# A change to a kernel

A Trainium2 kernel in raw Bass. Each change is traced through the code before it is run; then its result is given, and at the end why.

## The inputs

The reference program's inputs, by name, type and shape:

~~~text
x: float32 [8, 256, 128]
ctx_1024: float32 [8, 256, 128]
L0_attn_W_dkv: float32 [128, 32]
L0_attn_W_uk: float32 [32, 512]
L0_attn_W_uv: float32 [32, 512]
L0_attn_W_dq: float32 [128, 64]
L0_attn_W_uq: float32 [64, 512]
L0_attn_W_qr: float32 [64, 256]
L0_attn_W_kr: float32 [128, 32]
L0_attn_W_out: float32 [512, 128]
L0_attn_idx_wq: float32 [128, 256]
L0_attn_idx_wk: float32 [128, 64]
L0_attn_idx_w: float32 [4]
L0_attn_raw_delta: float32 [16]
L0_ffn_gate_w: float32 [8, 128]
L0_ffn_w1: float32 [8, 128, 512]
L0_ffn_b1: float32 [8, 512]
L0_ffn_w2: float32 [8, 512, 128]
L0_ffn_b2: float32 [8, 128]
~~~

## The kernel

This version passes the check below. Parts that the changes do not touch are left out, as marked.

~~~python
from contextlib import ExitStack
import numpy as np
import concourse.bass as bass
from concourse import mybir
from concourse.mybir import EngineType
ALU = mybir.AluOpType
ACT = mybir.ActivationFunctionType
F32 = mybir.dt.float32
BF16 = mybir.dt.bfloat16
U32 = mybir.dt.uint32
F32R = mybir.dt.float32r
I32 = mybir.dt.int32
AX = mybir.AxisListType.X
NB, L, DM = 8, 256, 128
NH, CKV, DR, DH, CQ = 8, 32, 32, 64, 64
WIN, FAR = 64, 32
NIH = 4
RH, RD = 16, 8
NE, FF = 8, 512
# ... lines 20 to 24 left out
SCALE = (DH + DR) ** -0.5
EPS = 1e-5
TAKEN = -3.4e38
NS = 20
SCORES_AT = (5.5, 6, 7, 8, 9.5, 10.5, 11.5, 12.5)
LEAD_A, LEAD_C, LEAD_D = 2, 2, 4
# ... lines 31 to 47 left out
def plan():
    at, free = {}, [(step, s) for step in range(2, NB) for s in TILE_SLOTS] + [(NB, s) for s in END_SLOTS]
# ... lines 50 to 55 left out
    gather, first, second, third = {}, {}, {}, {}
    for n in range(DENSE):
        g = GROUP_OF[n]
        if g < ALONE:
            step, s = ends[g]
# ... lines 61 to 65 left out
def constants():
# ... lines 67 to 81 left out
    two = lambda a, b: np.stack([a, b], 3).reshape(128, -1)
# ... lines 83 to 94 left out
    scale = base[None, None, :] ** (t[..., None] / 512.0)
# ... lines 96 to 121 left out
class Sig:
    def __init__(self, sem, per, lead=0):
        self.sem, self.per, self.lead = sem, per, lead
    def at(self, n, k):
        return (n + self.lead) * self.per + k
class Own:
    def __init__(self, eng, sig):
        self.eng, self.sig, self.n, self.k = eng, sig, 0, 0
    def batch(self, s, n):
        self.n = n
        if s < 0:
            assert self.k in (0, self.sig.per), (self.sig.sem.name, self.k, self.sig.per)
            self.k = 0
    def did(self, ins):
        ins.then_inc(self.sig.sem, 1)
        self.k += 1
        return self.k
    def wait(self, k):
        self.eng.wait_ge(self.sig.sem, self.sig.at(self.n, k))
# ... lines 141 to 146 left out
        self.first, self.last = (isinstance(n, int) and n == k for k in (0, NB - 1))
# ... lines 148 to 152 left out
def build(nc, io, out):
    ctx = ExitStack()
    with ctx:
        sb = lambda name, shape, dt=F32: ctx.enter_context(nc.sbuf_tensor(name, shape, dt))
        pb = lambda name: ctx.enter_context(nc.psum_tensor(name, [128, 512], F32))
        def sig(name, per, lead=0):
            return Sig(ctx.enter_context(nc.semaphore(name)), per, lead)
        con = constants()
        cat, parts = {}, []
        at = 0
# ... lines 163 to 173 left out
        C = lambda name, rows=128: cst[0:rows, cat[name][0]:cat[name][1]]
# ... lines 175 to 180 left out
        wuqT = early_s[:, 576:832].rearrange("p (a c) -> p a c", c=CQ)
        wukvT = early_s[:, 832:1088].rearrange("p (a c) -> p a c", c=CKV)
        wout = early_s[:, 1088:1600].rearrange("p (a c) -> p a c", c=DM)
        wqr = early_s[0:CQ, 1600:1856]
# ... lines 185 to 187 left out
        absq = early_w[0:CQ, 1536:1792]
        wdq, wdqT = early_w[:, 1792:1856], early_w[0:CQ, 1856:1984]
        wq_all = sb("wq_all", [128, 512])
        wvo = sb("wvo", [64, 4, DM])
        dl = sb("dl", [128, 6, 17])
        rot_c, rot_s = sb("rot_c", [128, 3, 2, 32]), sb("rot_s", [128, 3, 2, 32])
        rank_t = sb("rank_t", [96, FAR])
        rank_u = sb("rank_u", [96, FAR])
# ... lines 196 to 204 left out
        qn = sb("qn", [128, 2, NH, 128])
        pa, pr = sb("pa", [128, 2, 256]), sb("pr", [128, 2, 256])
# ... lines 207 to 209 left out
        ktab = sb("ktab", [128, 2, 96])
        kdn = sb("kdn", [128, 2, 128])
        ktop, krest = sb("ktop", [128, 192]), sb("krest", [128, 192])
        kspl = sb("kspl", [128, 2, 2, 96], F32R)
        kstk = sb("kstk", [128, 2, 2, 96], F32R)
        high = sb("high", [128, 1], U32)
# ... lines 216 to 233 left out
        r1, r2, rkn = (sb(n, [128, 2, DM]) for n in ("r1", "r2", "rkn"))
# ... lines 235 to 244 left out
        before, ones = sb("before", [128, 128], BF16), sb("ones", [128, 128], BF16)
# ... lines 246 to 248 left out
        flag, upto, row0 = sb("flag", [128, most]), sb("upto", [128, most]), sb("row0", [128, NE])
# ... lines 250 to 260 left out
        bG, bS = pb("bG"), pb("bS")
        bM = pb("bM")
        TURNED, LATENT, WEIGHED = 0, 256, 384
        bW = [pb("bW0"), pb("bW1")]
        bC = pb("bC")
        bH = pb("bH")
        bR = pb("bR")
        d_weights, d_out_weights, d_delta, d_late, d_tables = (
            sig(n, 0) for n in ("d_weights", "d_out_weights", "d_delta", "d_late", "d_tables"))
# ... lines 270 to 274 left out
        w_full, w_free = sig("w_full", 7), sig("w_free", 7)
        s_prep = sig("s_prep", 14)
        s_rot, s_sin, s_dl = (sig(n, 1) for n in ("s_rot", "s_sin", "s_dl"))
        s_zero = sig("s_zero", 1)
        s_pass = sig("s_pass", 0)
        a_full = sig("a_full", 15, 2)
        a_free = sig("a_free", 15, 2)
# ... lines 282 to 287 stand in the diff
        g_kv, g_q = sig("g_kv", 1, 1), sig("g_q", 2, 1)
        g_spl, g_top = sig("g_spl", 5, 1), sig("g_top", 1, 1)
        o_ready = sig("o_ready", 6, 2)
        g_full = sig("g_full", 12, 2)
# ... lines 292 to 331 left out
        def first_bank(g, t):
            return bH if g < ALONE else (bH, bG)[t % 2]
        def program(stage_a, stage_b, stage_c, stage_d, tile_list, tile, collect, summed, means, normed, dense, dense_end):
            listed = {GROUPS[g][0][-1] + 2: g for g in range(len(GROUPS))}
            for step in range(-2, NB + 1):
                def batch(k):
                    n = step + k
                    return Inst(n, n % 2, n // 2) if 0 <= n < NB else None
                for s in range(NS):
                    def run(f, at_, k, lead, low=0):
                        for own, i in ((at_ + lead, batch(k)), (at_ + lead - NS, batch(k + 1))):
                            if i is not None and own >= low:
                                if own == low:
                                    f(low - 1, i)
                                f(own, i)
# ... lines 347 to 363 stand in the diff
                        tile(*TILE_AT[step, s + 0.5], 0)
                        tile(*TILE_AT[step, s + 0.5], 1)
                    if (step, s) in GATHER_AT:
                        collect(GATHER_AT[step, s])
                    if (step, s) in SUM_AT:
                        summed(SUM_AT[step, s])
                    if (step, s) in MEAN_AT:
                        means(MEAN_AT[step, s])
                    if (step, s) in NORM_AT:
                        normed(NORM_AT[step, s])
# ... lines 374 to 392 left out
        def _(sp):
            for s_ in d_put + d_out:
                sp.sem_inc(s_.sem, s_.per * s_.lead)
# ... lines 396 to 409 left out
            load(d_out_weights, OUT_WEIGHTS, (
                (wqr[:, :], io["W_qr"]), (wout[:, :, :], io["W_out"].rearrange("(c p) n -> p c n", p=128)),
            ))
            sp.dma_start(xn[:, 0, :, :], io["x"][0].rearrange("(t p) d -> p t d", p=128)).then_inc(d_x[0].sem, 16)
            load(d_late, LATE, (
# ... lines 415 to 417 left out
            load(d_tables, TABLES, (
                (cst[:, at_[1]:], con_dram[:, at_[1]:]),
                (idxw[:, :], io["idx_w"].rearrange("(o n) -> o n", o=1).broadcast_to([128, NIH])),
            ))
            def stage_a(s, i):
                if s == 2 and not i.last:
                    q = 1 - i.par
                    sp.wait_ge(a_full.sem, a_full.at(i.n - 1, 1))
                    sp.dma_start(xn[:, q, :, :], io["x"][i.n + 1].rearrange("(t p) d -> p t d", p=128)).then_inc(d_x[q].sem, 16)
                if s == 13:
                    row = slots_dram[i.par]
                    put = row[0:128 * FAR].rearrange("(p j) -> p j", j=FAR)
                    sp.wait_ge(a_slot.sem, a_slot.at(i.n, 2))
                    sp.dma_start(put, ja[:, :]).then_inc(d_put[i.par].sem, 16)
                    put = row[128 * FAR:].rearrange("(p j) -> p j", j=FAR)
                    sp.dma_start(put, jb[:, :]).then_inc(d_put[i.par].sem, 16)
                    sp.wait_ge(d_put[i.par].sem, d_put[i.par].at(i.half, 32))
                    sp.wait_ge(o_ready.sem, o_ready.at(i.n - 1, 6))
                    sp.dma_start(sidx[:, :], row.rearrange("(o n) -> o n", o=1).broadcast_to([128, (L - WIN) * FAR])).then_inc(d_idx[i.par].sem, 16)
            def stage_b(s, i):
                if s == 2:
# ... lines 439 to 445 stand in the diff
                            m = min(4, n - r)
                            sp.dma_start(xs_dram[g][128 * r:128 * (r + m), :].rearrange("(p r) d -> p (r d)", p=128),
                                         zt[:, 0:128 * m]).then_inc(d_clear.sem, 16)
            def stage_c(s, i):
# ... lines 450 to 510 left out
            program(stage_a, stage_b, stage_c, stage_d, tile_list, tile, collect, summed, means, normed, dense, dense_end)
# ... lines 512 to 514 left out
        def _(pool):
            for s_ in (own_ga, g_kv, g_q, g_spl, own_gc, r_k, r_q, r_v):
                pool.sem_inc(s_.sem, s_.per * s_.lead)
            nc.gpsimd.memset(kdn[:, :, 32:96], 0.0).then_inc(s_zero.sem, 1)
            nc.gpsimd.memset(cnm[:, :, :, :], 0.0).then_inc(s_zero.sem, 1)
# ... lines 520 to 526 stand in the diff
            hv = lambda ap: ap.rearrange("p (h a d) -> p h a d", a=2, d=16)
            def stage_a(s, i):
                oa.batch(s, i.n)
                if s == 6:
                    pool.wait_ge(a_soft.sem, a_soft.at(i.n, 3))
                    pool.wait_ge(a_full.sem, a_full.at(i.n - 1, 11))
                    pool.wait_ge(g_spl.sem, g_spl.at(i.n - 1, 5))
                    a = oa.did(TT(ktab[:, :, 32:64], kr[:, :, :], ka[:, :, :], ALU.add))
                    b = oa.did(TT(ktab[:, :, 64:80], kr[:, :, 16:32], ka[:, :, 16:32], ALU.add))
                    b = oa.did(TT(ktab[:, :, 80:96], kr[:, :, 0:16], ka[:, :, 0:16], ALU.add))
                    c = oa.did(nc.gpsimd.tensor_copy(kdn[:, :, 0:32], ktab[:, :, 0:32]))
                    oa.wait(b)
                    d = oa.did(TT(kg1[:, :, :], ktab[:, :, 32:64], rot_c[:, 2, :, :], ALU.mult))
                    e = oa.did(TT(kg2[:, :, :], ktab[:, :, 64:96], rot_s[:, 2, :, :], ALU.mult))
                    oa.wait(e)
# ... lines 542 to 547 stand in the diff
                    oa.wait(a)
                    n4 = hv(pr[:, t, :])
                    pool.wait_ge(g_q.sem, g_q.at(i.n, t))
                    for kind in range(2):
                        if kind == 1:
                            oa.wait(oa.k)
                        c4 = hv(rot_c[:, kind, t, :]).broadcast_to([128, NH, 2, 16])
                        s4 = hv(rot_s[:, kind, t, :]).broadcast_to([128, NH, 2, 16])
                        a = oa.did(TT(hv(g1[:, :]), n4, c4, ALU.mult))
                        for h in range(2):
                            b = oa.did(TT(hv(g2[:, :])[:, :, h, :], n4[:, :, 1 - h, :], s4[:, :, h, :], ALU.mult))
                        oa.wait(b)
                        u, v = (g[:, :].rearrange("p (h d) -> p h d", d=32) for g in (g1, g2))
                        if kind == 0:
                            oa.did(TT(qn[:, t, :, 32:64], u, v, ALU.add))
                            oa.did(TT(qn[:, t, :, 64:96], u, v, ALU.add))
                        else:
                            TT(qn[:, t, :, 96:128], u, v, ALU.add).then_inc(g_q.sem, 1)
                if s == 11:
                    pool.wait_ge(g_kv.sem, g_kv.at(i.n, 1))
                    pool.wait_ge(g_full.sem, g_full.at(i.n - 2, 12))
                    table = ktab[:, :, :].rearrange("p t c -> p (t c)")
                    pool.wait_ge(g_top.sem, g_top.at(i.n, 1))
                    TT(krest[:, :], table, ktop[:, :], ALU.subtract).then_inc(g_spl.sem, 1)
                    pool.wait_ge(g_spl.sem, g_spl.at(i.n, 1))
                    two = lambda ap: ap.rearrange("p (t c) -> p t c", t=2)
                    nc.gpsimd.tensor_copy(kspl[:, i.par, 0, :], ktop[:, 0:96]).then_inc(g_spl.sem, 1)
                    nc.gpsimd.tensor_copy(kspl[:, i.par, 1, :], krest[:, 0:96]).then_inc(g_spl.sem, 1)
                    pool.wait_ge(g_spl.sem, g_spl.at(i.n, 3))
                    nc.gpsimd.tensor_copy(kstk[0:64, i.par, :, :], two(ktop[0:64, :])).then_inc(g_spl.sem, 1)
                    pool.wait_ge(g_spl.sem, g_spl.at(i.n, 4))
                    nc.gpsimd.tensor_copy(kstk[64:128, i.par, :, :], two(krest[0:64, :])).then_inc(g_spl.sem, 1)
                    pool.wait_ge(g_spl.sem, g_spl.at(i.n, 5))
            def stage_b(s, i):
                pass
            def rotate(dst, src, cos, sin, t1, t2, done):
# ... lines 584 to 590 left out
                TT(dst, t1[:, :, :], t2[:, :, :], ALU.add).then_inc(done.sem, 1)
            def stage_c(s, i):
# ... lines 593 to 598 left out
                if s == 0:
                    pool.wait_ge(c_av.sem, c_av.at(i.n - 1, 2))
                    pool.sem_inc(s_pass.sem, 1)
                    heads = lambda ap: ap.rearrange("p t (g v e) -> p t g v e", v=4, e=RD)
                    for v in range(4):
                        nc.gpsimd.tensor_copy(heads(cnm[:, :, v, :])[:, :, :, v, :],
                                              heads(cn[:, i.par, :, :])[:, :, :, v, :]).then_inc(r_v.sem, 1)
# ... lines 606 to 638 left out
            def summed(n):
# ... lines 640 to 645 left out
                gates = v8[:, n, :, 0:2].rearrange("p t (r o) -> p r t o", o=1).broadcast_to([128, 2, 2, DM])
                os_.wait(os_.did(TT(rows, rows, gates, ALU.mult)))
                os_.wait(os_.did(TT(a, rows[:, 0, :, :], rows[:, 1, :, :], ALU.add)))
                TT(a, a, x2[:, n, :, :], ALU.add).then_inc(f_sum.sem, 1)
            def means(n):
                pass
            def normed(n):
                p = n % 2
                pool.wait_ge(f_root.sem, f_root.at(n, 1))
                for t in range(2):
                    nc.gpsimd.tensor_scalar(acc[:, p, t, :], acc[:, p, t, :], fmv[:, t, 0:1], fln[:, 5, t:t + 1],
                                            ALU.subtract, ALU.mult).then_inc(f_ln.sem, 1)
# ... lines 658 to 661 left out
            program(stage_a, stage_b, stage_c, stage_d, tile_list, tile, collect, summed, means, normed, dense, dense_end)
            assert (oa.k, oc.k) == (own_ga.per, own_gc.per), ("own_ga", oa.k, own_ga.per)
        @block.tensor
        def _(pe):
            for s_ in (a_full, g_full, s_full, m_full, c_full, c_av, r_full):
                pe.sem_inc(s_.sem, s_.per * s_.lead)
            MM = nc.tensor.matmul
            ident = C("ident")
            def flip(dst, src, n, lo=0):
                return MM(dst, src, ident[lo:lo + n, lo:lo + n], is_transpose=True, start=True, stop=True)
            pe.wait_ge(d_weights.sem, WEIGHTS)
            for c in range(4):
                last = flip(bG[:, 64 * c:64 * c + 64], wuq[:, 128 * c:128 * c + 128], CQ)
            last.then_inc(w_full.sem, 1)
            for j, w in enumerate((wuk, wuv)):
                for c in range(4):
                    last = flip(bR[:, 32 * (4 * j + c):32 * (4 * j + c) + 32], w[:, 128 * c:128 * c + 128], CKV)
# ... lines 679 to 702 stand in the diff
                    pe.wait_ge(c_ret.sem, c_ret.at(*held["retained"]))
                if "logits" in held:
                    pe.wait_ge(r_lg.sem, r_lg.at(held["logits"], 1))
                if "counts" in held:
# ... lines 707 to 712 left out
            def stage_a(s, i):
                p = i.par
                def bank(u):
                    if u >= 2:
                        pe.wait_ge(a_free.sem, a_free.at(i.n, u - 1))
                    else:
                        pe.wait_ge(a_free.sem, a_free.at(i.n - 1, 14 + u))
                    return bW[(u + p) % 2]
                full = lambda ins: ins.then_inc(a_full.sem, 1)
# ... lines 722 to 733 stand in the diff
                                  start=True, stop=True)
                    full(last)
# ... lines 736 to 741 stand in the diff
                    for c in range(2):
                        for r in range(2):
                            lo = 64 * r
                            last = MM(both[r][:, 128 * c:128 * c + 128], qiT[lo:lo + 64, c, 0:128], kiT[lo:lo + 64, 0:128],
# ... lines 746 to 748 left out
                if s == 4.5:
                    both = bank(5), bank(6)
                    for c in range(2):
                        for r in range(2):
                            lo = 64 * r
                            last = MM(both[r][0:64, 192 * c:192 * c + 192], qiT[lo:lo + 64, c, 128:192], kiT[lo:lo + 64, :],
                                      start=True, stop=True)
# ... lines 756 to 761 stand in the diff
                if s == 6:
                    w = bank(9)
                    for t in range(2):
                        MM(w[:, 64 * t:64 * t + 64], xT[:, 128 * t:128 * t + 128], wkv[:, :], start=True, stop=True)
                    for c in range(6):
# ... lines 767 to 772 stand in the diff
                    for t in range(2):
                        last = flip(w[:, 128 * t:128 * t + 128], kdn[:, t, :], 128)
                    full(last)
                if s in (12, 12.5, 14, 14.5):
                    t = (int(s) - 12) // 2
                    pe.wait_ge(g_q.sem, g_q.at(i.n, t + 1))
                    for hg in [int(2 * s) % 2]:
                        w = bank(11 + 2 * t + hg)
                        for h in range(4):
                            last = flip(w[:, 128 * h:128 * h + 128], qn[:, t, 4 * hg + h, :], 128)
                        full(last)
            def gather(i, tile):
# ... lines 785 to 787 left out
                if g == 0:
                    pe.wait_ge(g_spl.sem, g_spl.at(i.n, 5))
                pe.wait_ge(g_out.sem, g_out.at(i.n, g))
                w = bG
# ... lines 792 to 798 left out
                for n, (table, kt) in enumerate(products):
                    last = MM(w[0:96, :], table, oh[:, pair % 2, kt, SLOTS * (tile % 2):SLOTS * (tile % 2) + SLOTS],
                              start=(n == 0), stop=(n == len(products) - 1))
                last.then_inc(g_full.sem, 1)
            def scores(i, tile):
# ... lines 804 to 810 left out
                if tile < T0:
                    MM(bS[:, o:o + 96], q, kd[:, p, 0:96], start=True, stop=True).then_inc(s_full.sem, 1)
# ... lines 813 to 846 left out
            def stage_b(s, i):
# ... lines 848 to 860 left out
                if 1 <= s <= NT + 1:
                    pe.wait_ge(m_out.sem, m_out.at(i.n, s - 1))
                    pe.sem_inc(s_pass.sem, 1)
# ... lines 864 to 870 left out
            def stage_c(s, i):
# ... lines 872 to 876 left out
                def bank(use):
                    u = C_AT[use]
                    emptied(C_USES[u - 1][0], i.n if u >= 1 else i.n - 1)
                    return bC
                full = lambda ins: ins.then_inc(c_full.sem, 1)
                if s == 0:
                    w = bank("out")
                    pe.wait_ge(m_out.sem, m_out.at(i.n, 17))
                    for t in range(2):
                        for h in range(4):
                            last = MM(w[:, 128 * t:128 * t + 128], ots[:, h, 128 * t:128 * t + 128], wvo[:, h, :],
                                      start=(h == 0), stop=(h == 3))
# ... lines 889 to 894 stand in the diff
                        last = flip(w[:, 128 * g:128 * g + 128], rks[:, t, g, :, :].rearrange("p a d -> p (a d)"), 128)
                    full(last)
                if s == -1:
                    w = bank("state")
                    full(MM(w[:, 0:128], rkn[:, 0, :], cn[:, p, 0, :], start=True, stop=True))
# ... lines 900 to 903 left out
                if s in (9, 14):
# ... lines 905 to 909 left out
                    if t == 1:
                        MM(bR[:, o:o + 128], st[:, :], qT[:, :], start=True, stop=True, skip_group_check=True)
                    held["retained"] = (i.n, t + 1)
                    for v in range(4):
                        for g in range(4):
                            last = MM(bR[32 * g:32 * g + 32, o:o + 128], cnm[:, t, v, 32 * g:32 * g + 32],
# ... lines 916 to 942 left out
            def stage_d(s, i):
# ... lines 944 to 950 left out
                if s == 2 and i.n != DENSE:
# ... lines 952 to 957 left out
                    MM(bR[:, 32:40], ones[:, :], hot[:, 1, :], start=False, stop=True, skip_group_check=True).then_inc(r_full.sem, 1)
# ... lines 959 to 974 left out
            def first(g, k):
# ... lines 976 to 1016 left out
            def dense(e):
                if e < NE:
                    t = TILES + e
                    pe.wait_ge(d_wt[t % NW].sem, d_wt[t % NW].at(t // NW, 16))
                    for half in range(2):
# ... lines 1022 to 1026 left out
                        for f in range(2):
                            lo = 256 * half + 128 * f
                            last = MM(w[:, 256 * f:256 * f + 256], wt[:, t % NW, lo:lo + 128], x2T[:, :], start=True, stop=True)
                        last.then_inc(e_first.sem, 1)
                if e >= 1:
# ... lines 1032 to 1038 left out
                    for r in range(2):
                        for f in range(4):
                            last = MM(bW[u % 2][:, 128 * r:128 * r + 128], hs[:, u % 2, f, 128 * r:128 * r + 128],
# ... lines 1042 to 1053 left out
            program(stage_a, stage_b, stage_c, stage_d, tile_list, tile, collect, summed, means, normed, dense, dense_end)
        @block.scalar
        def _(act):
            for s_ in (a_free, a_soft, own_aa, s_exp, m_out, c_freeA, c_ret, ln_rs, own_ac, r_ex, own_ad, f_rs):
                act.sem_inc(s_.sem, s_.per * s_.lead)
            AC = nc.scalar.activation
            copy = nc.scalar.copy
            act.wait_ge(d_delta.sem, DELTA)
            AC(dl[:, 1, :], dl[:, 0, :], ACT.Exp, scale=-1.0).then_inc(s_sin.sem, 1)
            act.wait_ge(s_dl.sem, 1)
            AC(dl[:, 4, :], dl[:, 2, :], ACT.Sin).then_inc(s_sin.sem, 1)
            AC(dl[:, 5, :], dl[:, 3, :], ACT.Sin).then_inc(s_sin.sem, 1)
            nc.scalar.preload_act_table_set("natural_log_exp_and_others")
            def empty(k, pairs):
                act.wait_ge(w_full.sem, k)
                for dst, src in pairs:
                    last = copy(dst, src)
                last.then_inc(w_free.sem, 1)
# ... lines 1072 to 1087 stand in the diff
                p = i.par
                full = lambda u: act.wait_ge(a_full.sem, a_full.at(i.n, u + 1))
                free = lambda ins: ins.then_inc(a_free.sem, 1)
                ring = lambda u: bW[(u + p) % 2]
                oa.batch(s, i.n)
# ... lines 1093 to 1104 stand in the diff
                        if r == 0:
                            act.wait_ge(own_va.sem, own_va.at(i.n, 0))
                        free(AC(ra[:, r::2, :], ring(3 + r)[:, 0:256].rearrange("p (c n) -> p c n", c=2), ACT.Relu))
                if s == 4.5:
                    for r in range(2):
                        full(5 + r)
                        free(AC(rb[:, r::2, :], ring(5 + r)[0:64, 0:384].rearrange("p (c n) -> p c n", c=2), ACT.Relu))
                if s in (5, 5.5):
                    for t in [int(2 * s) - 10]:
                        full(7 + t)
                        w = ring(7 + t)
                        act.wait_ge(g_q.sem, g_q.at(i.n - 1, t + 1))
                        act.wait_ge(a_full.sem, a_full.at(i.n, 0))
                        copy(qn[:, t, :, 0:32], w[:, 0:256].rearrange("p (h c) -> p h c", c=32))
                        k = oa.did(AC(pa[:, t, :], w[:, 256:512], ACT.Abs))
                        free(AC(pr[:, t, :], w[:, 256:512], ACT.Relu))
                        oa.wait(k)
                        k = oa.did(AC(pa[:, t, :], pa[:, t, :], ACT.Exp, scale=-1.0))
                        oa.wait(k)
                        AC(pa[:, t, :], pa[:, t, :], ACT.Ln, bias=1.0).then_inc(a_soft.sem, 1)
                if s == 6:
# ... lines 1126 to 1128 left out
                    act.wait_ge(g_spl.sem, g_spl.at(i.n, 0))
                    copy(ktab[:, :, 0:32], kv[:, :, 0:32])
                    act.wait_ge(m_full.sem, m_full.at(i.n - 2, 17))
                    copy(ckw[:, p, :, :], w[0:96, 128:320].rearrange("p (c n) -> p c n", c=6))
                    k = oa.did(AC(ka[:, :, :], kv[:, :, 32:64], ACT.Abs))
                    free(AC(kr[:, :, :], kv[:, :, 32:64], ACT.Relu))
                    oa.wait(k)
# ... lines 1136 to 1141 stand in the diff
                if s in (12, 12.5, 14, 14.5):
                    t = (int(s) - 12) // 2
                    for hg in [int(2 * s) % 2]:
                        u = 11 + 2 * t + hg
                        full(u)
                        dst = qall[:, p, 1024 * t:1024 * t + 1024].rearrange("p (t h) -> p h t", h=NH)[:, 4 * hg:4 * hg + 4, :]
                        free(copy(dst, ring(u)[:, :].rearrange("p (h t) -> p h t", h=4)))
            def stage_b(s, i):
# ... lines 1150 to 1152 left out
                if s == int(s):
                    if s < NT:
# ... lines 1155 to 1157 left out
                        AC(pp[:, s % 2, 0:w], bS[:, 0:w] if s < T0 else pp[:, s % 2, :], ACT.Exp, scale=1.0 if s < T0 else -1.0,
# ... lines 1159 to 1163 left out
                if 1 <= s <= NT + 1:
                    act.wait_ge(m_full.sem, m_full.at(i.n, s))
                    if s <= T0:
                        last = copy(pts[0:96, 0:128], bM[0:96, 0:128])
                    elif s <= NT:
                        last = copy(pts[:, :], bM[:, 0:256])
                    if T0 <= s < NT:
                        last = copy(vgs[:, s % 2, :], bM[:, LATENT:LATENT + 128])
# ... lines 1172 to 1177 left out
            def rsqrt_start(i, k):
# ... lines 1179 to 1181 left out
                AC(lnv[:, 2, :], lnv[:, 1, :], ACT.Exp, scale=-0.5).then_inc(ln_rs.sem, 1)
            def stage_c(s, i):
# ... lines 1184 to 1200 left out
                if s in (4.5, 9):
                    full("queries0" if s == 4.5 else "queries1")
                    for v in range(4):
                        last = AC(qV[:, :, v, :], bC[:, :].rearrange("p (g c) -> p g c", g=4), ACT.Copy,
                                  scale=C("variant")[:, v:v + 1])
# ... lines 1206 to 1213 left out
            def stage_d(s, i):
                if s == 0:
                    act.wait_ge(r_lg.sem, r_lg.at(i.n, 1))
                    AC(ex[:, :, :], lg[:, :, :], ACT.Exp).then_inc(r_ex.sem, 1)
# ... lines 1218 to 1234 left out
            def means(n):
                act.wait_ge(f_st.sem, f_st.at(n, 1))
                od.batch(-1, n)
                od.wait(od.did(AC(fln[:, 1, :], fln[:, 0, :], ACT.Ln)))
                AC(fln[:, 2, :], fln[:, 1, :], ACT.Exp, scale=-0.5).then_inc(f_rs.sem, 1)
# ... lines 1240 to 1255 left out
            program(stage_a, stage_b, stage_c, stage_d, tile_list, tile, collect, summed, means, normed, dense, dense_end)
            assert oa.k == own_aa.per and oc.k == own_ac.per, (oa.k, oc.k)
        @block.vector
        def _(dve):
            for s_ in (own_va, g_top, r_ks, r_qs, top_a, top_b, a_slot, o_ready, g_out, s_max, s_rec, s_nrm, c_freeV, ln_st, own_vc,
                       c_x1, c_x2, r_lg, r_m, r_place, own_vd, own_vf, f_st, ln_root):
                dve.sem_inc(s_.sem, s_.per * s_.lead)
            TT, TS, STT = nc.vector.tensor_tensor, nc.vector.tensor_scalar, nc.vector.scalar_tensor_tensor
            prep = Own(dve, s_prep)
            def link(ins):
                prep.wait(prep.did(ins))
            dve.wait_ge(s_zero.sem, 4)
            nc.vector.memset(rank_t[0:32, :], 1.0)
            dve.wait_ge(s_sin.sem, 1)
            link(TS(dl[:, 2, :], dl[:, 1, :], 1.0, None, ALU.add))
            link(nc.vector.reciprocal(dl[:, 1, :], dl[:, 2, :]))
            link(TS(dl[:, 2, :], dl[:, 1, :], -2 * np.pi, np.pi, ALU.mult, ALU.add))
            link(TS(dl[:, 2, :], dl[:, 2, :], 3.1415925, -3.1415925, ALU.min, ALU.max))
            TS(dl[:, 3, :], dl[:, 1, :], -np.pi, None, ALU.mult).then_inc(s_dl.sem, 1)
            dve.wait_ge(s_sin.sem, 3)
            link(TT(dl[:, 1, :], dl[:, 5, :], dl[:, 5, :], ALU.mult))
            link(TS(dl[:, 0, :], dl[:, 1, :], -2.0, 1.0, ALU.mult, ALU.add))
            link(TS(dl[:, 1, :], dl[:, 4, :], -1.0, None, ALU.mult))
            wide = lambda ap: ap.rearrange("p (g d) -> p g d", d=16)
            cd, sd = (dl[:, k:k + 1, 0:16].broadcast_to([128, 12, 16]) for k in (0, 1))
            rc, rs = (r[:, :, :, :].rearrange("p k t (h d) -> p (k t h) d", d=16) for r in (rot_c, rot_s))
            rt = wide(rot_t[:, :])
            dve.wait_ge(d_tables.sem, TABLES)
            link(TT(rc, wide(C("cos2")), cd, ALU.mult))
            link(TT(rt, wide(C("sin2")), sd, ALU.mult))
            link(TT(rc, rc, rt, ALU.subtract))
# ... lines 1287 to 1303 stand in the diff
            flat = lambda ap: ap.rearrange("p t c -> p (t c)")
            twice = lambda x: x[:, :, :].rearrange("p t (g o d) -> p (t g) o d", g=4, o=1).broadcast_to([128, 8, 2, 32])
            def split(top, rest, x, done, first):
                mask = high[:, 0:1].rearrange("p (a b c) -> p a b c", a=1, b=1) if len(x.shape) == 4 else high[:, 0:1]
                TT(top.bitcast(U32), x.bitcast(U32), mask.broadcast_to(list(x.shape)), ALU.bitwise_and).then_inc(done.sem, 1)
                dve.wait_ge(done.sem, first)
                TT(rest, x, top, ALU.subtract).then_inc(done.sem, 1)
            def weighted(raw, dst, cut, n):
                k = ov.did(TS(dst, raw[:, 0, :], idxw[0:n, 0:1], None, ALU.mult))
                for h in range(1, NIH):
                    ov.wait(k)
                    k = ov.did(STT(dst, raw[:, h, :], idxw[0:n, h:h + 1], dst, ALU.mult, ALU.add))
# ... lines 1316 to 1332 left out
            def stage_a(s, i):
                ov.batch(s, i.n)
                if s == 4:
                    dve.wait_ge(a_free.sem, a_free.at(i.n, 5))
                    weighted(ra, sa[:, :], C("cut_a"), 128)
# ... lines 1338 to 1348 stand in the diff
                        top(i, ka_, top_a, sa[:, :], va, ia)
                    if 0 <= kb_ < 11:
                        top(i, kb_, top_b, sbb[:, :], vb, ib)
                if s == 12:
                    dve.wait_ge(d_put[1 - i.par].sem, d_put[1 - i.par].at(i.half - 1 + i.par, 32))
                    dve.wait_ge(top_a.sem, top_a.at(i.n, 11))
# ... lines 1355 to 1360 stand in the diff
                    return
                if s in (1.25, 3.25, 5.25, 7.25, 9.25, 11.25):
                    s = int(s)
                    c = s // 2
# ... lines 1365 to 1369 left out
                    last = TS(oh[:, c % 2, 0, :], src, C("key_no")[:, keys:keys + 1], None, ALU.is_equal)
                    if c >= 4:
                        last = TS(oh[:, c % 2, 1, :], src, C("key_no")[:, 2:3], None, ALU.is_equal)
                    last.then_inc(o_ready.sem, 1)
                    return
                if s == int(s) + 0.75 and s < NT:
# ... lines 1376 to 1381 left out
                    TS(ppn[:, t % 2, 0:w], pp[:, t % 2, 0:w], rls[:, t % 2:t % 2 + 1], None,
                       ALU.mult).then_inc(s_nrm.sem, 1)
# ... lines 1384 to 1394 left out
                if T0 <= s + 1 < NT:
# ... lines 1396 to 1398 left out
                    TT(gs[:, g % 2, :].rearrange("p (t j) -> p t j", j=FAR),
                       bG[0:96, :].rearrange("p (t j) -> p t j", j=FAR),
                       rank_t[:, :].rearrange("p (o j) -> p o j", o=1).broadcast_to([96, TQ, FAR]),
                       ALU.mult).then_inc(g_out.sem, 1)
            def moments(own, y, stats, m, ln, done):
                for t in range(2):
                    k = own.did(nc.vector.bn_stats(stats[:, t, :], y[:, t, :]))
                own.wait(k)
# ... lines 1407 to 1409 left out
                own.wait(k)
                TS(ln[:, 0, :], m[:, :, 1], EPS, None, ALU.add).then_inc(done.sem, 1)
            def root(own, ln, done):
                own.wait(own.did(STT(ln[:, 3, :], ln[:, 2, :], -0.5, ln[:, 0, :], ALU.mult, ALU.mult)))
                own.wait(own.did(TT(ln[:, 4, :], ln[:, 3, :], ln[:, 2, :], ALU.mult)))
                STT(ln[:, 5, :], ln[:, 4, :], 1.5, ln[:, 2, :], ALU.add, ALU.mult).then_inc(done.sem, 1)
            def normalise(own, i, k, x, y, m, ln, done):
# ... lines 1417 to 1419 left out
                TS(x[:, 1, :], y[:, 1, :], m[:, 1, 0:1], ln[:, 5, 1:2], ALU.subtract, ALU.mult).then_inc(done.sem, 1)
            def stage_c(s, i):
# ... lines 1422 to 1425 left out
                two = lambda ap: ap.rearrange("p (t c) -> p t c", t=2)
# ... lines 1427 to 1467 left out
            def router(i):
# ... lines 1469 to 1492 left out
                TT(hot[:, :, :], hm[:, i.par, 0, :, :], hm[:, i.par, 1, :, :], ALU.add).then_inc(r_m.sem, 1)
# ... lines 1494 to 1505 left out
            def stage_d(s, i):
# ... lines 1507 to 1515 left out
                if s == 3 and i.n != DENSE:
# ... lines 1517 to 1521 left out
                    TT(taken[:, :], bR[:, 32:40], since, ALU.add).then_inc(r_place.sem, 1)
            ol, os_ = Own(dve, own_vl), Own(dve, own_vs)
            def tile_list(g):
# ... lines 1525 to 1556 left out
                TS(lrow[:, g, :], owner[:, :], NE - 1.0, None, ALU.min).then_inc(l_row.sem, 1)
            def tile(g, k, q):
# ... lines 1559 to 1566 left out
                if q == 1 and 0 <= k < n:
# ... lines 1568 to 1572 left out
                    TT(ot[:, t % NO, :], w, wt[:, t % NW, B2_AT:], ALU.add).then_inc(t_out.sem, 1)
# ... lines 1574 to 1588 left out
            def dense(e):
# ... lines 1590 to 1598 left out
                if e >= 1:
# ... lines 1600 to 1604 left out
                    dve.sem_inc(e_out.sem, 1)
            def dense_end():
# ... lines 1607 to 1611 left out
                for r in range(2):
                    TS(accd[:, r, :], accd[:, r, :], fmv[:, r, 0:1], fln[:, 5, r:r + 1], ALU.subtract, ALU.mult).then_inc(e_ln.sem, 1)
            program(stage_a, stage_b, stage_c, stage_d, tile_list, tile, collect, summed, means, normed, dense, dense_end)
            assert ov.k == own_va.per and oc.k == own_vc.per, (ov.k, oc.k)
WEIGHTS, OUT_WEIGHTS, DELTA, LATE, TABLES = 16 * 6, 16 * 2, 16 * 2, 16 * 5, 16 * 2
# ... lines 1617 to 1641 left out
~~~

## The check

Each version is built for the chip and then run in the instruction-level simulator with its race detector on. The run must end, and the outputs must be finite and agree with the reference within bounds. A version can fail by a data race, a semaphore race, a deadlock, NaN or inf, wrong values, a read of memory that it has not written, or a refusal by the build. The simulator fills memory that was never written with NaN and refuses most reads of bytes that still belong to an earlier tile.

## Change 1, to the kernel above

~~~diff
--- before.py
+++ after.py
@@ -282,6 +282,7 @@
         own_aa = sig("own_aa", 6, 1)
         a_soft = sig("a_soft", 3, 1)
         own_va = sig("own_va", 10, 1)
+        own_vq, v_q = sig("own_vq", 8), sig("v_q", 1)
         top_a, top_b = sig("top_a", 11, 1), sig("top_b", 11, 1)
         a_slot = sig("a_slot", 2, 1)
         own_ga = sig("own_ga", 24, 1)
@@ -347,17 +348,25 @@
                     def part(q):
                         if (step, s) in TILE_AT:
                             tile(*TILE_AT[step, s], q)
-                    run(stage_a, s, 1, LEAD_A)
+                    if step == 0 and s == 1:
+                        for own in (1, 1.5):
+                            stage_a(own, batch(1))
+                    if step != -1 or s < NS - LEAD_A:
+                        run(stage_a, s, 1, LEAD_A)
                     run(stage_c, s, -1, LEAD_C, FIRST_C)
                     run(stage_b, s, 0, 0)
                     run(stage_d, s, -2, LEAD_D)
                     part(0)
                     run(stage_b, s + 0.25, 0, 0)
-                    run(stage_a, s + 0.5, 1, LEAD_A)
+                    if step != -1 or s < NS - LEAD_A:
+                        run(stage_a, s + 0.5, 1, LEAD_A)
                     run(stage_c, s + 0.5, -1, LEAD_C, FIRST_C)
                     run(stage_d, s + 0.5, -2, LEAD_D)
                     run(stage_b, s + 0.75, 0, 0)
                     part(1)
+                    if step == 0 and s == 0:
+                        for own in (-1, 0):
+                            stage_a(own, batch(1))
                     if s == LIST_SLOT and step in listed:
                         tile_list(listed[step])
                     if (step, s + 0.5) in TILE_AT:
@@ -439,7 +448,7 @@
                     sp.wait_ge(c_av.sem, c_av.at(i.n - 2, 2))
                     sp.dma_start(xr[:, i.par, :, :], io["x"][i.n].rearrange("(t p) d -> p t d", p=128)).then_inc(d_cx[i.par].sem, 16)
                     sp.dma_start(cn[:, i.par, :, :], io["ctx"][i.n].rearrange("(t p) d -> p t d", p=128)).then_inc(d_cx[i.par].sem, 16)
-                if s == 3 and i.first:
+                if s == 3 and i.n == 1:
                     sp.wait_ge(s_zero.sem, 4)
                     for g, (_, n) in enumerate(GROUPS):
                         for r in range(0, n, 4):
@@ -520,7 +529,7 @@
             nc.gpsimd.memset(high[:, :], 0xFFFFF000).then_inc(s_zero.sem, 1)
             nc.gpsimd.memset(zt, 0.0).then_inc(s_zero.sem, 1)
             pool.wait_ge(s_zero.sem, 4)
-            pool.wait_ge(s_rot.sem, 2)
+            pool.wait_ge(s_rot.sem, 1)
             TT = nc.gpsimd.tensor_tensor
             oa = Own(pool, own_ga)
             oc = Own(pool, own_gc)
@@ -542,6 +551,14 @@
                     TT(kdn[:, :, 96:128], kg1[:, :, :], kg2[:, :, :], ALU.add).then_inc(g_kv.sem, 1)
                 if s in (7, 9):
                     t = (s - 7) // 2
+                    if i.first and t == 1:
+                        oa.wait(oa.k)
+                        pool.wait_ge(g_q.sem, g_q.at(i.n, 1))
+                        pool.wait_ge(v_q.sem, 1)
+                        pool.sem_inc(own_ga.sem, 9)
+                        oa.k += 9
+                        pool.sem_inc(g_q.sem, 1)
+                        return
                     pool.wait_ge(a_soft.sem, a_soft.at(i.n, t + 1))
                     pool.wait_ge(a_full.sem, a_full.at(i.n, 0))
                     a = oa.did(TT(pr[:, t, :], pr[:, t, :], pa[:, t, :], ALU.add))
@@ -679,24 +696,25 @@
             last.then_inc(w_full.sem, 1)
             flip(bS[0:CQ, 0:128], wdq[:, :], 128)
             flip(bS[:, 128:136], gate[:, :], NE).then_inc(w_full.sem, 1)
-            pe.wait_ge(w_free.sem, 3)
-            for h in range(NH):
-                lo = 64 * (h % 2)
-                last = MM((bM, bC)[h % 2][0:CQ, 32 * (h // 2):32 * (h // 2) + 32], wuqT[lo:lo + 64, h // 2, :], wukvT[lo:lo + 64, h // 2, :],
-                          start=True, stop=True)
-            last.then_inc(w_full.sem, 1)
-            pe.wait_ge(d_out_weights.sem, OUT_WEIGHTS)
-            for j in range(2):
-                for h in range(j, NH, 2):
-                    lo, r = 64 * j, 32 * j
-                    last = MM(bW[j][r:r + CKV, 128 * (h // 2):128 * (h // 2) + 128], wukvT[lo:lo + 64, 4 + h // 2, :],
-                              wout[lo:lo + 64, h // 2, :], start=True, stop=True)
+            def absorb():
+                pe.wait_ge(w_free.sem, 3)
+                for h in range(NH):
+                    lo = 64 * (h % 2)
+                    last = MM((bM, bC)[h % 2][0:CQ, 32 * (h // 2):32 * (h // 2) + 32], wuqT[lo:lo + 64, h // 2, :], wukvT[lo:lo + 64, h // 2, :],
+                              start=True, stop=True)
                 last.then_inc(w_full.sem, 1)
-            pe.wait_ge(w_free.sem, 4)
-            MM(bG[:, 0:256], wdqT[:, :], absq[:, :], start=True, stop=True)
-            MM(bG[:, 256:512], wdqT[:, :], wqr[:, :], start=True, stop=True).then_inc(w_full.sem, 1)
-            pe.wait_ge(w_free.sem, 7)
-            pe.wait_ge(d_late.sem, LATE)
+            def query_weights():
+                pe.wait_ge(d_out_weights.sem, OUT_WEIGHTS)
+                pe.wait_ge(w_free.sem, 4)
+                MM(bG[:, 0:256], wdqT[:, :], absq[:, :], start=True, stop=True)
+                MM(bG[:, 256:512], wdqT[:, :], wqr[:, :], start=True, stop=True).then_inc(w_full.sem, 1)
+            def out_weights():
+                for j in range(2):
+                    for h in range(j, NH, 2):
+                        lo, r = 64 * j, 32 * j
+                        last = MM((bC, bH)[j][r:r + CKV, 128 * (h // 2):128 * (h // 2) + 128], wukvT[lo:lo + 64, 4 + h // 2, :],
+                                  wout[lo:lo + 64, h // 2, :], start=True, stop=True)
+                    last.then_inc(w_full.sem, 1)
             held = {}
             def emptied_r():
                 if "retained" in held:
@@ -722,12 +740,15 @@
                 if s == 0:
                     w = bank(0)
                     pe.wait_ge(d_x[p].sem, d_x[p].at(i.half, 16))
-                    pe.wait_ge(w_free.sem, 7)
                     for t in range(2):
                         last = flip(w[:, 128 * t:128 * t + 128], xn[:, p, t, :], 128)
                     full(last)
+                    if i.first:
+                        absorb()
                 if s == 1:
                     w = bank(1)
+                    if i.first:
+                        pe.wait_ge(d_late.sem, LATE)
                     pe.wait_ge(a_free.sem, a_free.at(i.n, 1))
                     for c in range(2):
                         last = MM(w[:, 192 * c:192 * c + 192], iwq[:, 128 * c:128 * c + 128], xT[:, 64:256],
@@ -736,6 +757,8 @@
                 if s == 1.5:
                     w = bank(2)
                     full(MM(w[:, 0:192], iwk[:, :], xT[:, 0:192], start=True, stop=True))
+                    if i.first:
+                        query_weights()
                 if s == 3:
                     pe.wait_ge(a_free.sem, a_free.at(i.n, 3))
                     both = bank(3), bank(4)
@@ -756,6 +779,8 @@
                             if c == 1:
                                 full(last)
                 if s in (5, 5.5):
+                    if i.first:
+                        pe.wait_ge(w_free.sem, 5)
                     for t in [int(2 * s) - 10]:
                         w = bank(7 + t)
                         full(MM(w[:, :], xT[:, 128 * t:128 * t + 128], wq_all[:, :], start=True, stop=True))
@@ -767,6 +792,8 @@
                         last = MM(w[0:96, 128 + 32 * c:160 + 32 * c], xT[:, 32 * c:32 * c + 96], wkv[:, 0:32],
                                   start=True, stop=True)
                     full(last)
+                    if i.first:
+                        out_weights()
                 if s == 9:
                     w = bank(10)
                     pe.wait_ge(g_kv.sem, g_kv.at(i.n, 1))
@@ -889,6 +916,8 @@
                     full(last)
                 if s in (-2, -1.5):
                     t = int(2 * s + 4)
+                    if i.first and t == 0:
+                        pe.wait_ge(w_free.sem, 7)
                     w = bank(f"keys{t}")
                     pe.wait_ge(r_ks.sem, r_ks.at(i.n, 2))
                     for g in range(4):
@@ -1072,16 +1101,13 @@
             empty(1, [(wuqT[:, :, :], bG[:, 0:256].rearrange("p (c n) -> p c n", c=4))])
             empty(2, [(wukvT[:, :, :], bR[:, 0:256].rearrange("p (c n) -> p c n", c=8))])
             empty(3, [(wdqT[:, :], bS[0:CQ, 0:128]), (gateT[:, :], bS[:, 128:136])])
-            act.wait_ge(w_full.sem, 4)
-            heads = absq[:, :].rearrange("q (c j n) -> q j c n", j=2, n=CKV)
-            for j in range(2):
-                last = AC(heads[:, j, :, :], (bM, bC)[j][0:CQ, 0:128].rearrange("q (c n) -> q c n", c=4), ACT.Copy,
-                          scale=SCALE)
-            last.then_inc(w_free.sem, 1)
-            for j in range(2):
-                r = slice(32 * j, 32 * j + CKV)
-                empty(5 + j, [(wvo[r, :, :], bW[j][r, :].rearrange("p (c n) -> p c n", c=4))])
-            empty(7, [(wq_all[:, :], bG[:, :])])
+            def absorbed():
+                act.wait_ge(w_full.sem, 4)
+                heads = absq[:, :].rearrange("q (c j n) -> q j c n", j=2, n=CKV)
+                for j in range(2):
+                    last = AC(heads[:, j, :, :], (bM, bC)[j][0:CQ, 0:128].rearrange("q (c n) -> q c n", c=4), ACT.Copy,
+                              scale=SCALE)
+                last.then_inc(w_free.sem, 1)
             oa = Own(act, own_aa)
             oc = Own(act, own_ac)
             def stage_a(s, i):
@@ -1093,12 +1119,16 @@
                 if s == 0:
                     full(0)
                     free(copy(xT[:, :], ring(0)[:, 0:256]))
+                    if i.first:
+                        absorbed()
                 if s == 1:
                     full(1)
                     free(copy(qiT[:, :, :], ring(1)[:, 0:384].rearrange("p (c n) -> p c n", c=2)))
                 if s == 1.5:
                     full(2)
                     free(copy(kiT[:, :], ring(2)[:, 0:192]))
+                    if i.first:
+                        empty(5, [(wq_all[:, :], bG[:, :])])
                 if s == 3:
                     for r in range(2):
                         full(3 + r)
@@ -1136,6 +1166,10 @@
                     k = oa.did(AC(ka[:, :, :], ka[:, :, :], ACT.Exp, scale=-1.0))
                     oa.wait(k)
                     AC(ka[:, :, :], ka[:, :, :], ACT.Ln, bias=1.0).then_inc(a_soft.sem, 1)
+                if s == 7 and i.first:
+                    for j in range(2):
+                        r = slice(32 * j, 32 * j + CKV)
+                        empty(6 + j, [(wvo[r, :, :], (bC, bH)[j][r, :].rearrange("p (c n) -> p c n", c=4))])
                 if s == 9:
                     full(10)
                     copy(kd[:, p, :], ring(10)[:, 0:256]).then_inc(a_free.sem, 1)
@@ -1287,17 +1321,46 @@
             link(TT(rs, wide(C("ssin2")), cd, ALU.mult))
             link(TT(rt, wide(C("scos2")), sd, ALU.mult))
             TT(rs, rs, rt, ALU.add).then_inc(s_rot.sem, 1)
-            for lo in (32, 64):
-                r = slice(lo, lo + 32)
-                link(TS(rank_u[r, :], C("rank_a")[r, :], dl[r, 0, 16:17], None, ALU.mult))
-                last = STT(rank_t[r, :], C("rank_b")[r, :], dl[r, 1, 16:17], rank_u[r, :], ALU.mult, ALU.add)
-            last.then_inc(s_rot.sem, 1)
-            nc.vector.memset(ones[:, :], 1.0)
-            nc.vector.memset(row0[:, :], 0.0)
-            nc.vector.tensor_copy(before[:, :], C("before"))
-            dve.wait_ge(s_rot.sem, 2)
+            dve.wait_ge(s_rot.sem, 1)
             dve.wait_ge(d_late.sem, LATE)
-            assert prep.k == s_prep.per, prep.k
+            def ranks():
+                for lo in (32, 64):
+                    r = slice(lo, lo + 32)
+                    link(TS(rank_u[r, :], C("rank_a")[r, :], dl[r, 0, 16:17], None, ALU.mult))
+                    last = STT(rank_t[r, :], C("rank_b")[r, :], dl[r, 1, 16:17], rank_u[r, :], ALU.mult, ALU.add)
+                last.then_inc(s_rot.sem, 1)
+                nc.vector.memset(ones[:, :], 1.0)
+                nc.vector.memset(row0[:, :], 0.0)
+                nc.vector.tensor_copy(before[:, :], C("before"))
+                dve.wait_ge(s_rot.sem, 2)
+                assert prep.k == s_prep.per, prep.k
+            def second_half():
+                oq = Own(dve, own_vq)
+                hv = lambda ap: ap.rearrange("p (h a d) -> p h a d", a=2, d=16)
+                dve.wait_ge(a_soft.sem, a_soft.at(0, 2))
+                oq.wait(oq.did(TT(pr[:, 1, :], pr[:, 1, :], pa[:, 1, :], ALU.add)))
+                n4 = hv(pr[:, 1, :])
+                one, two = (r[:, :, :].rearrange("p t d -> p (t d)") for r in (r1, r2))
+                u, v = (r.rearrange("p (h d) -> p h d", d=32) for r in (one, two))
+                for kind in range(2):
+                    if kind == 1:
+                        oq.wait(oq.k)
+                    c4 = hv(rot_c[:, kind, 1, :]).broadcast_to([128, NH, 2, 16])
+                    s4 = hv(rot_s[:, kind, 1, :]).broadcast_to([128, NH, 2, 16])
+                    oq.did(TT(hv(one), n4, c4, ALU.mult))
+                    for h in range(2):
+                        k = oq.did(TT(hv(two)[:, :, h, :], n4[:, :, 1 - h, :], s4[:, :, h, :], ALU.mult))
+                    oq.wait(k)
+                    if kind == 0:
+                        oq.did(TT(qn[:, 1, :, 32:64], u, v, ALU.add))
+                        oq.did(TT(qn[:, 1, :, 64:96], u, v, ALU.add))
+                    else:
+                        TT(qn[:, 1, :, 96:128], u, v, ALU.add).then_inc(v_q.sem, 1)
+            def top_keys(i):
+                dve.wait_ge(g_kv.sem, g_kv.at(i.n, 1))
+                dve.wait_ge(g_spl.sem, g_spl.at(i.n - 1, 5))
+                TT(ktop[:, :].bitcast(U32), ktab[:, :, :].rearrange("p t c -> p (t c)").bitcast(U32), high[:, 0:1].broadcast_to([128, 192]),
+                   ALU.bitwise_and).then_inc(g_top.sem, 1)
             ov, oc = Own(dve, own_va), Own(dve, own_vc)
             def settled():
                 dve.sem_inc(s_pass.sem, 1)
@@ -1338,11 +1401,8 @@
                 if s == 5:
                     dve.wait_ge(a_free.sem, a_free.at(i.n, 7))
                     weighted(rb, sbb[:, :], C("cut_b", 64), 64)
-                if s == 9:
-                    dve.wait_ge(g_kv.sem, g_kv.at(i.n, 1))
-                    dve.wait_ge(g_spl.sem, g_spl.at(i.n - 1, 5))
-                    TT(ktop[:, :].bitcast(U32), ktab[:, :, :].rearrange("p t c -> p (t c)").bitcast(U32), high[:, 0:1].broadcast_to([128, 192]),
-                       ALU.bitwise_and).then_inc(g_top.sem, 1)
+                if s == 9 and not i.first:
+                    top_keys(i)
                 for d in range(2) if s == int(s) else ():
                     ka_, kb_ = 2 * (s - 5) + d, 2 * (s - 6) + d
                     if 0 <= ka_ < 11:
@@ -1355,6 +1415,10 @@
                     nc.vector.tensor_copy(ja[:, :], ia[:, :]).then_inc(a_slot.sem, 1)
                     dve.wait_ge(top_b.sem, top_b.at(i.n, 11))
                     nc.vector.tensor_copy(jb[:, :], ib[:, :]).then_inc(a_slot.sem, 1)
+                    if i.first:
+                        second_half()
+                        top_keys(i)
+                        ranks()
             def stage_b(s, i):
                 p = i.par
                 if s < 0:
~~~

### Trace

1. Hunks in order.
- Signals: adds `own_vq` (per 8) and `v_q` (per 1).
- `program`: at step -1 slots 18 and 19 drop `stage_a`; at step 0 batch 1 gets -1 and 0 at the end of slot 0, and 1 and 1.5 at the start of slot 1.
- SP: the `xs_dram` clear from `zt` moves from batch 0 to batch 1.
- Pool: the start waits `s_rot` 1; stage 9 of batch 0 becomes waits plus `sem_inc` on `own_ga` and `g_q`.
- PE: weight products become `absorb` (bM, bC), `query_weights` (bG) and `out_weights` (bC, bH), called inside `stage_a` of batch 0; new waits on `d_late`, `w_free` 5 and 7.
- ACT: matching `absorbed`, `empty(5)`, `empty(6 + j)`.
- DVE: `ranks`, `second_half` (writes `r1`, `r2`, `pr`, `qn`) and `top_keys` run at stage 12 of batch 0.

2. Batch 1 order. At step 0, slot 0, `run(stage_a, s, 1, LEAD_A)` calls own = 2 for n = 1, then 2.5, and only afterwards -1 and 0. Does stage 2 need stage 0? SP at 2 waits `a_full.at(0, 1)` and loads x[2] into xn[0]; batch 0 has consumed that buffer. No printed PE, ACT, Pool or DVE branch has s == 2. `Own.batch(2, 1)` only sets n; the later batch(-1, 1) meets k equal to per and clears it. Stages 1 and 1.5 come before 3 in slot 1. Stages 20 and above of batch 0 are also dropped at step -1, and the largest printed stage is 14.5. The order holds on every engine alike.

3. Ring at the late stage 0 of batch 1. `bank(0)` waits `a_free.at(0, 14)` and takes bW[1]. Use 13 of batch 0, also in bW[1], is the fourteenth free. The bank is empty.

4. `w_full` and `w_free` numbering. PE increments: 1, 2, 3 at the start, 4 in `absorb`, 5 in `query_weights`, 6 and 7 in `out_weights`. ACT waits 1, 2, 3, then 4 in `absorbed`, 5 for `wq_all`, 6 and 7 for `wvo`; its frees run 1 to 7 in that order. PE waits 3 in `absorb`, 4 in `query_weights`, 5 at stage 5, 7 at stage_c -2. Each wait precedes its consumer.

5. Startup deadlock. PE stage 0: `bank(0)` needs (-1+2)*15+14 = 29 of `a_free`, and the lead gives 30; it flips x, signals, then `absorb` waits `w_free` 3, which ACT gives before its own stages. ACT stage 0 does `full(0)`, frees xT, then waits `w_full` 4, already issued by PE. PE 1.5 issues `full` before `query_weights` waits `w_free` 4; ACT 1.5 then takes 5. PE stage 6 signals before `out_weights`; ACT takes 6 and 7 at stage 7. No cycle.

6. PSUM reuse. `absorb` writes bM and bC, with the two row groups in different banks. bG is rewritten by `query_weights` after `w_free` 3 covered the read of wuqT. `out_weights` rewrites bC: ACT's read of it ended at `w_free` 4, waited by PE in `query_weights`. j = 0 goes to bC rows 0:32, j = 1 to bH rows 32:64, again separate banks for separate row tiles, which by the Trainium skill's PSUM page cannot access the same bank at the same time. Next users: stage_c -2 waits `w_free` 7, covering bC and bH; gather's bG comes after the stage 5 wait on `w_free` 5. bM and bS are clear by 4 and 3. Printed expert use of bH starts at step 2.

7. Operands now read later. `wqr` and `wout` come under `d_out_weights`, waited in `query_weights`, ahead of `out_weights`. `iwq`, `iwk` come after `d_late`, waited at stage 1. `wq_all` is guarded by 5, `wvo` by the wait on 7, earlier in PE order than its use at stage_c 0. What `early_s` and `early_w` overlay is left out, so whether a buffer written in stages 0 to 6 shares those bytes cannot be seen.

8. `second_half` count: add 1; kind 0 gives 1 + 2 + 2, so 6; kind 1 gives 3, so 9. `own_vq` has per 8. Does 8 harm? `at(0, 9)` is (0+0)*8+9 = 9, no `batch(-1)` is called on `oq`, and nine increments arrive. The value 8 never enters a printed check.

9. `second_half` data. `a_soft.at(0, 2)` = 5 means both Ln writes of `pa` have finished; the Relu on `pr` stands before Exp and Ln in ACT's in-order queue, and ScalarE is strict FIFO in the skill's account. The add is awaited, products awaited through k, and at kind 1 `oq.wait(oq.k)` covers the two qn writes before `one` and `two` are overwritten. Shapes: r1 and r2 flatten to 256, hv gives [128, 8, 2, 16]; every operand starts at partition 0 in SBUF, so the quadrant hazard of the Vector page does not arise. rot_c and rot_s stand behind `s_rot` 1.

10. Pool substitute. At stage 9, `oa.k` is 6 + 9 = 15 and own_ga waits for 24 + 15 = 39; g_q waits for 3; then `v_q` 1. The `sem_inc` of 9 brings own_ga to 48 and k to 24, equal to per; g_q becomes 4. Are these sequencer increments ordered after the engine's? Both counts were awaited first, so yes. PE at stage 14 waits g_q 4, which follows `v_q`, which follows the last qn write. ACT's batch 1 rewrite of `pa` and `pr` waits `g_q.at(0, 2)`, the same chain.

11. Can Pool and DVE block each other? Pool halts at stage 9 until DVE stage 12. DVE before that needs `a_free` 5 and 7, its own top signals and `d_put` at lead. ACT to stage 9 needs PE, and PE stage 9 needs `g_kv` from Pool stage 6, already past. `top_keys` needs `g_kv.at(0,1)` and g_spl at 5, its lead. Pool stage 11 then gets `g_top`. SP stage 13 needs only `a_slot`, `d_put` and `o_ready` at lead. Nothing closes a loop.

12. `r1` and `r2` against Pool's later rotations in stage_c: Pool reaches those only after its `v_q` wait, and `v_q` rises with DVE's last read of them. Ordered.

13. `ranks` delayed. `prep` keeps n = 0 and k continuing, so the link totals and the final assert are unchanged. `rank_t` is first read by DVE in stage_b of step 0, after `dve.wait_ge(s_rot.sem, 2)` at step -1. `before` and `ones` feed PE only in stage_d, from step 1, behind `r_m` from later DVE work. Pool's weakened wait still covers rot_c and rot_s, its printed tables.

14. Clear at batch 1. It is issued at step 1 slot 3; batch 0's stage_d opens at step 1 slot 16. The wait on `d_clear` is in left-out lines, as is what `zt` overlays and whether it is reused during step 0.

15. Weighing. No printed line yields a fault. The riskiest new access is DVE's writing of `qn` and scratch `r1`/`r2` in Pool's stead; it is closed by `pool.wait_ge(v_q.sem, 1)`. Residual risk lies in the unseen overlays of `early_s`, `early_w` and `zt`, where a race would be the failure. The forecast is a pass.

Verdict before the run: it passes the check (chance of passing: 80 in 100).

### Result

The version passed the check. It also gave the right result on a Trainium2 chip.

## Why change 1 passed

A near version failed with a semaphore race:

~~~text
SemaphoreRace: PE (I-2318) waits for semaphore $135 g_q >= 3, which can be met by Pool (I-1369) (incremented it to 3) and also by Pool (I-1372) (incremented it to 4): on hardware the wait may pass after either.
~~~

From that version to this one:

~~~diff
--- before.py
+++ after.py
@@ -553,4 +553,6 @@
                     t = (s - 7) // 2
                     if i.first and t == 1:
+                        oa.wait(oa.k)
+                        pool.wait_ge(g_q.sem, g_q.at(i.n, 1))
                         pool.wait_ge(v_q.sem, 1)
                         pool.sem_inc(own_ga.sem, 9)
~~~

It could most easily have broken in Pool's substitute for `s in (7, 9)` at `i.first and t == 1`. There `pool.sem_inc(g_q.sem, 1)` is a sequencer increment. The increment just before it on `g_q` is carried by the engine instruction that writes `qn[:, t, :, 96:128]` for t = 0.

`g_q` has per 2 and lead 1, so PE's stage 12 wait is `g_q.at(0, 1)` = (0+1)*2+1 = 3. `pool.wait_ge(g_q.sem, g_q.at(i.n, 1))` holds the sequencer until that write has taken the count to 3, so only the substitute can make it 4.

The near version lacks this line and `oa.wait(oa.k)`. Its `pool.wait_ge(v_q.sem, 1)` follows DVE, not Pool's own last write. The message names the result: `g_q >= 3` can be met by I-1369 or by I-1372. By the count (lead 2, then 3 from the t = 0 write, then 4 from the substitute), I-1369 is the t = 0 engine write and I-1372 the `sem_inc`; PE could then transpose `qn` for t = 0 too early.

`oa.wait(oa.k)` waits for 39 on `own_ga` before 9 is added, but the last `oa.wait(b)` of stage 7 has already waited for that count (b is 15 there), so by the printed code this line adds no order. A version without that line alone: not run.

The deciding rule is in the message. The Trainium skill's PSUM page gives the ground: the sequencer waits for dispatch, not completion.

The trace in hindsight. Step 10 decided it: both counts are awaited before the sequencer's increments. For `g_q` that is exactly what the near version lacks; 39 on `own_ga` it had already awaited in stage 7. Recounted: 24 + 15 = 39, 39 + 9 = 48, `g_q` 3 then 4, nine `oq` increments.



Step 15 ranked the `v_q` wait as the closing line for the riskiest access. That wait does protect `qn` for t = 1, but the near version kept it and still raced, so the wait on `g_q` before it matters as much.

Steps 7 and 14 left the overlays of `early_s`, `early_w` and `zt` open on left-out lines; the pass shows no fault there in the simulator, and the chip run gave the right result. Steps 12 and 13 also lean on left-out uses of `r1`, `r2`, `before` and `ones`.

To carry over. Where a change replaces engine-completed increments by a bare `sem_inc` on the same semaphore, check that the `sem_inc` is ordered after the earlier engine increments, as when the sequencer first waits for the count that they will reach, or after each wait that it could otherwise meet. A wait on another engine's semaphore does it only if it brings one of these two orders; the wait on `v_q` here brings neither.
